# A change to a kernel

A Trainium2 kernel in raw Bass. Each change is traced through the code before it is run; then its result is given, and at the end why.

## The inputs

The reference program's inputs, by name, type and shape:

~~~text
x: float32 [2, 256, 256]
ctx_1024: float32 [2, 4096, 256]
mask_BxS2_bk0: bool [2, 4096]
mask_BxS2_ik0: int32 [2, 4096]
L0_xattn_Wq: float32 [256, 256]
L0_xattn_bq: float32 [256]
L0_xattn_Wk: float32 [256, 256]
L0_xattn_bk: float32 [256]
L0_xattn_Wv: float32 [256, 256]
L0_xattn_bv: float32 [256]
L0_xattn_Wo: float32 [256, 256]
L0_xattn_bo: float32 [256]
L0_attn_scale1: float32 [256]
L0_attn_scale2: float32 [256]
L0_attn_gamma: float32 [256]
L0_attn_qkv_w: float32 [768, 256]
L0_attn_proj_w: float32 [256, 256]
L0_attn_proj_b: float32 [256]
L0_attn_conv1_w: float32 [512, 256]
L0_attn_conv1_b: float32 [512]
L0_attn_conv2_w: float32 [256, 512]
L0_attn_conv2_b: float32 [256]
L0_ffn_w1_w: float32 [1024, 256]
L0_ffn_w1_s: float32 [1024]
L0_ffn_w2_w: float32 [1024, 256]
L0_ffn_w2_s: float32 [1024]
L0_ffn_h1_w: float32 [1024, 1024]
L0_ffn_h1_s: float32 [1024]
L0_ffn_h2_w: float32 [1024, 1024]
L0_ffn_h2_s: float32 [1024]
L0_ffn_w3_w: float32 [256, 1024]
L0_ffn_w3_s: float32 [256]
L1_xattn_Wq: float32 [256, 256]
L1_xattn_bq: float32 [256]
L1_xattn_Wk: float32 [256, 256]
L1_xattn_bk: float32 [256]
L1_xattn_Wv: float32 [256, 256]
L1_xattn_bv: float32 [256]
L1_attn_Wq: float32 [256, 256]
L1_attn_Wk: float32 [256, 256]
L1_attn_Wv: float32 [256, 256]
L1_attn_gamma: float32 [1]
L1_ffn_gate_w: float32 [8, 256]
L1_ffn_w_gate: float32 [8, 128, 256]
L1_ffn_w_up: float32 [8, 128, 256]
L1_ffn_w_down: float32 [8, 256, 128]
L2_xattn_Wq: float32 [256, 256]
L2_xattn_bq: float32 [256]
L2_xattn_Wk: float32 [256, 256]
L2_xattn_bk: float32 [256]
L2_xattn_Wv: float32 [256, 256]
L2_xattn_bv: float32 [256]
L2_attn_W_k: float32 [256, 256]
L2_attn_W_v: float32 [256, 256]
L2_attn_W_o: float32 [256, 256]
L2_ffn_router_w: float32 [256, 8]
L2_ffn_router_b: float32 [8]
L2_ffn_routed_w1: float32 [8, 256, 128]
L2_ffn_routed_w3: float32 [8, 256, 128]
L2_ffn_routed_w2: float32 [8, 128, 256]
L2_ffn_shared_w1: float32 [2, 256, 128]
L2_ffn_shared_w3: float32 [2, 256, 128]
L2_ffn_shared_w2: float32 [2, 128, 256]
L3_xattn_q_w: float32 [256, 256]
L3_xattn_q_b: float32 [256]
L3_xattn_k_w: float32 [256, 256]
L3_xattn_k_b: float32 [256]
L3_xattn_v_w: float32 [256, 256]
L3_xattn_v_b: float32 [256]
L3_attn_Wq: float32 [256, 256]
L3_attn_Wk: float32 [256, 256]
L3_attn_Wv: float32 [512, 256]
L3_attn_Wg: float32 [512, 256]
L3_attn_Wo: float32 [256, 512]
L3_attn_gnorm_w: float32 [128]
L3_ffn_wq: float32 [256, 256]
L3_ffn_bq: float32 [256]
L3_ffn_wk: float32 [256, 256]
L3_ffn_bk: float32 [256]
L3_ffn_wv: float32 [256, 256]
L3_ffn_bv: float32 [256]
L3_ffn_wo: float32 [256, 256]
L3_ffn_bo: float32 [256]
L3_ffn_ln1_g: float32 [256]
L3_ffn_ln1_b: float32 [256]
L3_ffn_ln2_g: float32 [256]
L3_ffn_ln2_b: float32 [256]
L3_ffn_wr: float32 [256, 8]
L3_ffn_w1: float32 [8, 256, 1024]
L3_ffn_b1: float32 [8, 1024]
L3_ffn_w2: float32 [8, 1024, 256]
L3_ffn_b2: float32 [8, 256]
~~~

## The kernel

This version passes the check below. Parts that the changes do not touch are left out, as marked.

~~~python
from contextlib import ExitStack
import numpy as np
import concourse.bass as bass
from concourse import mybir
ALU = mybir.AluOpType
ACT = mybir.ActivationFunctionType
F32 = mybir.dt.float32
BF16 = mybir.dt.bfloat16
U8 = mybir.dt.uint8
I32 = mybir.dt.int32
AX = mybir.AxisListType.X
T = 512
KEYS = 4096
BIG = float(2 ** 30)
PACK = {
    "c": [("ident", 128), ("triu", 128), ("iota8", 32), ("ones", 128)],
    "s0": [("Wq", 512), ("Wk", 512), ("Wv", 512), ("Wo", 512), ("bq", 2), ("bk", 2), ("bv", 2), ("bo", 256)],
    "s1": [("qkv", 1536), ("proj", 512), ("conv1", 1024), ("conv2", 1024), ("s1", 2), ("s2", 2),
           ("gamma", 256), ("pb", 256), ("c1b", 4), ("c2b", 256), ("bd16", 128)],
    "s2": [("w1", 2048), ("w2", 2048), ("w3", 2048), ("w1s", 8), ("w2s", 8), ("h1s", 8), ("h2s", 8), ("w3s", 256)],
    "s2h": [(f"h{i}", 1024) for i in range(16)],
    "s3": [("Wq", 512), ("Wk", 512), ("Wv", 512), ("bq", 2), ("bk", 2), ("bv", 256)],
    "s4": [("Wq", 512), ("Wk", 512), ("Wv", 512), ("gamma", 1)],
    "s5": [("gate", 16), ("esel", 1024)] + [(f"{k}{e}", 256) for e in range(8) for k in ("g", "u", "d")],
    "s6": [("Wq", 512), ("Wk", 512), ("Wv", 512), ("bq", 2), ("bk", 2), ("bv", 256)],
# ... lines 26 to 33 stand in the diff
            ("g1", 2), ("b1n", 2), ("g2", 2), ("b2n", 2), ("wr", 16), ("b1", 64), ("b2", 256), ("dsel", 128)],
    "s11e": [(f"{k}{e}", 2048) for e in range(8) for k in ("w1_", "w2_")],
}
def places():
    at, where, span = 0, {}, {}
    for stage, entries in PACK.items():
        start = at
        for name, cols in entries:
            where[stage, name] = (at - start, cols)
            at += cols
        span[stage] = (start, at - start)
    return where, span, at
WHERE, SPAN, TOTAL = places()
class Queue:
    def __init__(self, sem):
        self.sem, self.ops, self.n, self.seen, self.pending = sem, [], 0, {}, []
    def __call__(self, fn, *deps):
        need = {}
        for s, v in flat(deps) + self.pending:
            if v > max(self.seen.get(s, 0), need.get(s, 0)):
                need[s] = v
        self.pending = []
        self.seen.update(need)
        self.n += 1
        self.ops.append((list(need.items()), fn))
        return (self.sem, self.n)
    def now(self):
        return (self.sem, self.n)
# ... lines 62 to 66 left out
def flat(deps):
    out = []
    for d in deps:
        if d is None:
            continue
        if isinstance(d, list):
            out += flat(d)
        else:
            out.append(d)
    return out
class Ring:
    def __init__(self, slots):
        self.slots, self.free, self.i = slots, [None] * len(slots), 0
    def take(self):
        k = self.i % len(self.slots)
        self.i += 1
        return k, self.slots[k], self.free[k]
    def give(self, k, tok):
        self.free[k] = tok
def perceiver(nc, pack, x_in, ctx_n, ctx_t, mask0, mask1, out, only=(0, 99)):
    with ExitStack() as ctx:
        def sb(name, shape, dt=F32):
            return ctx.enter_context(nc.sbuf_tensor(name, shape, dt))
        PS = ctx.enter_context(nc.psum_tensor("PS", [128, 8, 512], F32))
        CT = sb("CT", [128, 2, 8192])
        CN = sb("CN", [128, 64, 256])
        X = sb("X", [128, 4, 256])
        H = sb("H", [128, 4, 256])
        HT = sb("HT", [128, 2, 512])
        CST = sb("CST", [128, SPAN["c"][1]])
        SM = sb("SM", [128, 1200])
        AR = sb("AR", [128, 15640])
        CNf = CN[:].rearrange("p a b -> p (a b)")
        CTf = CT[:].rearrange("p a b -> p (a b)")
        sems = {n: ctx.enter_context(nc.semaphore("s_" + n)) for n in ("pe", "dve", "act", "pool")}
        PE, DV, AC, PL = (Queue(sems[n]) for n in ("pe", "dve", "act", "pool"))
        V, A, G, TE = nc.vector, nc.scalar, nc.gpsimd, nc.tensor
        SP = []
        count = [0]
        def load(dst, src, *deps):
            count[0] += 1
            s = ctx.enter_context(nc.semaphore(f"d{count[0]}"))
            SP.append((flat(deps), dst, src, s))
            return (s, 16)
# ... lines 111 to 117 left out
        def sm(*shape):
            n = int(np.prod(shape))
            a = SM[:, sm_at[0]:sm_at[0] + n]
            sm_at[0] += n
            if len(shape) == 2:
                a = a.rearrange("p (a b) -> p a b", b=shape[1])
            if len(shape) == 3:
                a = a.rearrange("p (a b c) -> p a b c", b=shape[1], c=shape[2])
            return a
        def view(base, off, *shape):
            n = int(np.prod(shape))
            a = base[:, off:off + n]
            if len(shape) == 2:
                a = a.rearrange("p (a b) -> p a b", b=shape[1])
            if len(shape) == 3:
                a = a.rearrange("p (a b c) -> p a b c", b=shape[1], c=shape[2])
            if len(shape) == 4:
                a = a.rearrange("p (a b c d) -> p a b c d", b=shape[1], c=shape[2], d=shape[3])
            return a
# ... lines 137 to 144 left out
        def mat(a, kt):
            return a.rearrange("p (k o) -> p k o", k=kt)
        def tok(i):
            return slice(i * 128, i * 128 + 128)
        def mms(*jobs):
            def go():
                for o, l, r, a, z in jobs:
                    last = TE.matmul(o, l, r, start=a, stop=z, skip_group_check=True)
                return last
            return go
        def sum_jobs(o, pairs, first=True, final=True):
            n = len(pairs)
            return [(o, l, r, first and k == 0, final and k == n - 1) for k, (l, r) in enumerate(pairs)]
        cst, t_cst = weights("c", CST, 0)
        ident = cst["ident"]
        PB = Ring([0, 1, 2, 3, 4, 5])
        t_x = load(X[:], x_in.rearrange("b (i p) d -> p (b i) d", p=128))
        def bank():
            k, b, dep = PB.take()
            return k, PS[:, b, :], dep
        both = [0]
        def copy(o, i, *deps):
            both[0] ^= 1
            if both[0]:
                return DV(lambda: V.tensor_copy(o, i), *deps)
            return AC(lambda: A.copy(o, i), *deps)
        def to_T(src, dst, deps, post=None):
            ts = []
            for i in range(4):
                k, ps, free = bank()
                def go(i=i, ps=ps):
                    TE.transpose(ps[:, 0:128], src[:, i, 0:128], ident)
                    return TE.transpose(ps[:, 128:256], src[:, i, 128:256], ident)
                t = PE(go, free, deps[i], t_cst)
                if post is None:
                    t = copy(dst[:, :, tok(i)], ps[:, 0:256].rearrange("p (k t) -> p k t", k=2), t)
                    ts.append(t)
                    PB.give(k, t)
                else:
                    t = [post(dst[:, kt, tok(i)], ps[:, kt * 128:kt * 128 + 128], kt, t) for kt in range(2)]
                    ts.append(t)
                    PB.give(k, t)
            return ts
# ... lines 188 to 191 left out
        def norm_rows(src, dst, deps, eps=1e-5):
            st, mv, rs = sm(4, 6), sm(4, 2), sm(4)
            ts = []
            for i in range(4):
                t = DV(lambda i=i: V.bn_stats(st[:, i, :], src[:, i, :]), deps)
                ts.append(DV(lambda i=i: V.bn_aggr(mv[:, i, :], st[:, i, :]), t))
            t = rsqrt(rs, mv[:, :, 1], 1.0, eps, ts)
            return [DV(lambda i=i: V.tensor_scalar(dst[:, i, :], src[:, i, :], mv[:, i, 0:1], rs[:, i:i + 1],
                                                   ALU.subtract, ALU.mult), t) for i in range(4)]
# ... lines 201 to 207 left out
        def add_to_x(ps, i, n, t):
            v = X[:, i:i + n, :].rearrange("p a b -> p (a b)")
            return DV(lambda: V.tensor_tensor(v, ps, v, ALU.add), t)
        def add_row_x(row, *deps):
            return [PL(lambda i=i: G.tensor_tensor(X[:, i, :], X[:, i, :], row, ALU.add), *deps) for i in range(4)]
        def xattn(stage, W, t_w, scale, t_ct, t_cn, masks, last):
# ... lines 214 to 224 left out
                t = DV(lambda m=m, ps=ps: V.tensor_scalar(QT[:, m, :], ps, W["bq"][:, m:m + 1], scale,
                                                          ALU.add, ALU.mult), t)
# ... lines 227 to 279 left out
            for i in range(4):
# ... lines 281 to 283 left out
                O = PS[:, 6 + i % 2, 0:256]
                def turn(c, i=i):
                    k, ps, free = bank()
                    def go():
                        for y in range(4):
                            u = c * 4 + y
                            l = TE.transpose(ps[:, y * 128:y * 128 + 128], S[i % 2][:, u * 128:u * 128 + 128], ident)
                        return l
                    t = PE(go, free, t_s[i])
                    kk, pt, pfree = PTR.take()
# ... lines 294 to 297 left out
                for c in range(8):
                    kk, pt, t = nxt.pop(0)
                    if c + 2 < 8:
                        nxt.append(turn(c + 2))
                    jobs = [(O, pt[:, y * 128:y * 128 + 128], CN[:, b * 32 + c * 4 + y, :],
# ... lines 303 to 310 left out
            if "Wo" in W:
# ... lines 312 to 314 left out
                for m in range(2):
                    k, ps, free = bank()
                    t = PE(mms(*sum_jobs(ps, [(Wv[:, kt, tok(m)], OT[:, kt, :]) for kt in range(2)])), free, t_ot)
                    t = DV(lambda m=m, ps=ps: V.tensor_scalar(CX[:, m, :], ps, W["bv"][:, m:m + 1], None, ALU.add),
# ... lines 319 to 322 left out
            else:
                t_row = add_row_x(W["bv"], hs, t_w)
                src, Wf, tc = OT, Wv, t_ot
            for i in range(4):
                k, ps, free = bank()
                t = PE(mms(*sum_jobs(ps[:, 0:256], [(src[:, kt, tok(i)], Wf[:, kt, :]) for kt in range(2)])), free, tc)
                t = add_to_x(ps[:, 0:256], i, 1, [t, t_row[i]])
                PB.give(k, t)
        QN = HT
        OB = H
        t_x_now = [t_x]
        W0, t_w0 = weights("s0", AR, 12288)
        MB = view(AR, 10240, 2048).bitcast(BF16)
        MW = [view(AR, 4096, 1024).bitcast(I32), view(AR, 14600, 1024).bitcast(I32)]
        MU = [w.bitcast(U8) for w in MW]
        t_ct, t_cn = [], []
        t_mu = [load(MW[b], mask0[b:b + 1, :].partition_broadcast(128)) for b in range(2)]
        for q in range(4):
            t_ct.append(load(CT[:, :, q * 1024:q * 1024 + 1024], ctx_t[:, :, q * 1024:q * 1024 + 1024]))
        for q in range(2):
            t_cn.append(load(CN[:, q * 16:q * 16 + 16, :], ctx_n[:, q * 16:q * 16 + 16, :]))
        for q in range(4, 8):
            t_ct.append(load(CT[:, :, q * 1024:q * 1024 + 1024], ctx_t[:, :, q * 1024:q * 1024 + 1024]))
        for q in range(2, 4):
            t_cn.append(load(CN[:, q * 16:q * 16 + 16, :], ctx_n[:, q * 16:q * 16 + 16, :]))
        def bounds(b, *deps):
            return DV(lambda: V.tensor_scalar(MB, MU[b], 2 * BIG, -BIG, ALU.mult, ALU.add), t_mu[b], *deps)
        if only[0] <= 0 <= only[1]:
# ... lines 351 to 356 stand in the diff
            hs = norm_rows(X, H, None)
            Y, Z = view(AR, o, 4, 256), view(AR, o + 1024, 4, 256)
            ZT = HT
            OT = view(AR, o + 2048, 2, 512)
            QF = view(AR, o + 3072, 2, 512)
            KV = view(AR, o + 4096, 4, 512)
            HD = view(AR, o + 6144, 4, 512)
            KM = view(AR, o + 6144, 2, 2, 128)
            KS = view(AR, o + 6656, 2, 2, 128)
            tmp = view(AR, o + 7168, 2, 512)
            qkv, proj, conv1, conv2 = mat(W["qkv"], 2), mat(W["proj"], 2), mat(W["conv1"], 2), mat(W["conv2"], 4)
            def scaled(col):
                def post(dst, ps, kt, t):
                    return DV(lambda: V.tensor_scalar(dst, ps, col[:, kt:kt + 1], 16.0 + 1e-6, ALU.mult, ALU.mult),
                              t, t_w)
                return post
            rs = rms_rows(H, Z, Y, hs)
            t_zt = to_T(Z, ZT, rs, scaled(W["s1"]))
            t_qf = []
            for m in range(2):
                k, ps, free = bank()
                t = PE(mms(*sum_jobs(ps, [(qkv[:, kt, tok(m)], ZT[:, kt, :]) for kt in range(2)])), free, t_zt)
                t = AC(lambda m=m, ps=ps: A.activation(QF[:, m, :], ps, ACT.Square), t)
                PB.give(k, t)
                t_qf.append(AC(lambda m=m: A.activation(QF[:, m, :], QF[:, m, :], ACT.Exp, scale=-0.5), t))
            t_kv = []
            for i in range(4):
                k, ps, free = bank()
                t = PE(mms(*sum_jobs(ps, [(ZT[:, kt, tok(i)], qkv[:, kt, 256:768]) for kt in range(2)])), free, t_zt)
                t1 = AC(lambda i=i, ps=ps: A.activation(KV[:, i, 0:256], ps[:, 0:256], ACT.Square), t)
                t2 = DV(lambda i=i, ps=ps: V.tensor_copy(KV[:, i, 256:512], ps[:, 256:512]), t1)
                PB.give(k, [t1, t2])
                t_kv.append([t2, AC(lambda i=i: A.activation(KV[:, i, 0:256], KV[:, i, 0:256], ACT.Exp, scale=-0.5),
# ... lines 390 to 393 left out
            for b in range(2):
                for m in range(2):
                    k, ps, free = bank()
                    jobs = sum_jobs(ps[:, 0:128], [(KV[:, 2 * b + i, tok(m)], KV[:, 2 * b + i, 256 + m * 128:384 + m * 128])
# ... lines 398 to 400 left out
                    t1 = DV(lambda b=b, m=m, ps=ps: V.tensor_tensor(KM[:, b, m, :], ps[:, 0:128], W["bd16"], ALU.mult), t)
                    c = ksum[:, 2 * b + m:2 * b + m + 1]
                    t2 = DV(lambda c=c, ps=ps: V.tensor_copy(c, ps[:, 128:129]), t)
                    PB.give(k, [t1, t2])
                    t2 = DV(lambda b=b, m=m, c=c: V.tensor_scalar(KS[:, b, m, :], W["bd16"], c, None, ALU.mult), t2)
# ... lines 406 to 421 left out
                t = DV(lambda y=y, ps=ps: V.tensor_tensor(y, ps[:, 0:256], W["pb"], ALU.add), t)
# ... lines 423 to 498 left out
        def stage_4(f):
# ... lines 500 to 502 left out
            FT, GT = view(AR, 2048, 2, 512), view(AR, 3072, 2, 512)
            HV = view(AR, 4096, 4, 256)
            P, PT = view(AR, 5120, 4, 256), view(AR, 6144, 4, 256)
# ... lines 506 to 534 left out
                def go(i=i, ps=ps):
                    TE.transpose(ps[:, 0:128], P[:, i, 0:128], ident)
                    return TE.transpose(ps[:, 128:256], P[:, i, 128:256], ident)
# ... lines 538 to 577 left out
            def go():
                for i in range(4):
                    l = TE.transpose(ps[0:8, tok(i)], R[:, i, :], ident)
                return l
# ... lines 582 to 660 left out
        def heads_max(QA, kcols, nch, width, g, b, MX, NM, *deps):
            ts = []
            for i in range(2):
                tt = tok(2 * b + i)
                for c in range(nch):
                    for j in range(4):
                        r = slice(32 * j, 32 * j + 32)
                        k, ps, free = bank()
                        t = PE(mms((ps[:, 0:width], QA[r, g, tt], kcols(c)[r], True, True)), free, *deps)
                        t = DV(lambda i=i, j=j, c=c, ps=ps: V.tensor_reduce(MX[:, i, j, c:c + 1], ps[:, 0:width],
                                                                            AX, ALU.max), t, *deps)
                        PB.give(k, t)
                        ts.append(t)
            out_ts = []
            for i in range(2):
                nm = NM[:, i, :].rearrange("p (j r) -> p j r", j=4)[:, :, 16]
                out_ts.append(DV(lambda i=i, nm=nm: V.tensor_reduce(nm, MX[:, i, :, 0:nch], AX, ALU.max), ts))
            last_mm = PE.now()
            for i in range(2):
                k, ps, free = bank()
                t = PE(lambda i=i, ps=ps: TE.transpose(ps[:, 0:128], NM[:, i, :], ident), free, out_ts[i])
                q = QA[:, g, tok(2 * b + i)]
                t = DV(lambda q=q, ps=ps: V.tensor_tensor(q, ps[:, 0:128], q, ALU.add), t, last_mm)
                PB.give(k, t)
                out_ts[i] = t
            return out_ts
        def heads_mix(QA, krow, vrow, nkt, g, b, CTX, PTR, cb, *deps):
            C = PS[:, 6 + cb % 2, 0:256]
            pend = []
            def pv(kt, jj, kk, pt, t):
                jobs = []
                for y in range(2):
                    j = 2 * jj + y
                    h = 4 * g + j
                    jobs.append((C[32 * j:32 * j + 32, :], vrow(kt)[:, 17 * h:17 * h + 32], pt[:, y, :],
                                 kt == 0, kt == nkt - 1))
                t = PE(mms(*jobs), t, c_free[cb % 2])
                PTR.give(kk, t)
                return t
            for kt in range(nkt):
                for jj in range(2):
                    k, ps2, free = pair()
                    jobs = []
                    for y in range(2):
                        r = slice(32 * (2 * jj + y), 32 * (2 * jj + y) + 32)
                        jobs.append((ps2[:, y, 0:256], krow(kt)[r], QA[r, g, b * 256:b * 256 + 256], True, True))
                    t = PE(mms(*jobs), free, *deps)
                    kk, pt, pf = PTR.take()
                    t = AC(lambda ps2=ps2, pt=pt: A.activation(pt, ps2[:, :, 0:256], ACT.Exp), t, pf)
                    give_pair(k, t)
                    pend.append((kt, jj, kk, pt, t))
                    if len(pend) > 2:
                        pv(*pend.pop(0))
            while pend:
                t = pv(*pend.pop(0))
            t = DV(lambda: V.tensor_copy(CTX[:, g, b * 256:b * 256 + 256], C), t)
            c_free[cb % 2] = t
            return t
# ... lines 719 to 726 left out
        def heads_norm(CTX, RC, dsel, t_c):
            ts = []
            for g in range(4):
                k, ps, free = bank()
                t = PE(mms((ps, dsel, CTX[:, g, :], True, True)), free, t_c)
                t = DV(lambda g=g, ps=ps: V.reciprocal(RC[:, g % 2, :], ps), t)
                PB.give(k, t)
                ts.append(DV(lambda g=g: V.tensor_tensor(CTX[:, g, :], CTX[:, g, :], RC[:, g % 2, :], ALU.mult), t))
            return ts
        def values(W_, HTs, n, vrow, row, t_dep, t_ones):
            k, ps, free = bank()
            t = PE(mms(*sum_jobs(ps[:, 0:256], [(HTs[kt], W_[:, kt, :]) for kt in range(2)])), free, t_dep)
            o = vrow(n)[:, 0:272].rearrange("p (h r) -> p h r", r=17)[:, :, 0:16]
            p = ps[:, 0:256].rearrange("p (h r) -> p h r", r=16)
            if row is None:
                t = DV(lambda: V.tensor_copy(o, p), t, t_ones)
            else:
                t = DV(lambda: V.tensor_tensor(o, p, row.rearrange("p (h r) -> p h r", r=16), ALU.add), t, t_ones)
            PB.give(k, t)
            return t
        def stage_7(f):
# ... lines 748 to 752 left out
            QP, SQ = view(AR, o + 8832, 512), view(AR, o + 9344, 512)
            BD = view(AR, o + 8832, 4, 128)
            RC = view(AR, o + 7296, 2, 512)
            Wkp, Wk, Wvp, Wo = mat(W["Wkp"], 2), mat(W["Wk"], 2), mat(W["Wvp"], 2), mat(W["Wo"], 4)
            t_ones = PL(lambda: G.memset(VP, 1.0))
            t_ht = to_T(H, HT, norm_rows(X, H, None))
            t_a = []
            td = None
            for g in range(4):
                k, ps, free = bank()
                t = PE(mms(*sum_jobs(ps, [(Wkp[:, kt, tok(g)], HT[:, kt, :]) for kt in range(2)])), free, t_ht, t_w)
                t1 = DV(lambda ps=ps: V.tensor_copy(QP, ps), t, td)
                t2 = AC(lambda ps=ps: A.activation(SQ, ps, ACT.Square), t1, td)
# ... lines 766 to 769 left out
                ta = DV(lambda g=g, p=p1: V.scalar_tensor_tensor(out=KA[:, g, :], in0=p, scalar=W["c17"], in1=QP,
# ... lines 771 to 783 left out
            tv = [values(Wk, [HT[:, kt, tok(n)] for kt in range(2)], n, lambda n: VP[:, n, :], None, None, t_ones)
                  for n in range(4)]
            t_c = []
# ... lines 787 to 790 left out
            t_n = heads_norm(CTX, RC, W["dsel"], [t_c, PE.now()])
            AO = QA
            ts = []
            for g in range(4):
# ... lines 795 to 798 left out
                ts.append(t)
            for i in range(4):
                k, ps, free = bank()
                t = PE(mms(*sum_jobs(ps[:, 0:256], [(AO[:, g, tok(i)], Wo[:, g, :]) for g in range(4)])), free, ts)
                t = add_to_x(ps[:, 0:256], i, 1, t)
                PB.give(k, t)
            return fence()
        if only[0] <= 7 <= only[1]:
            f = stage_7(f)
        def stage_8(f):
            W, t_w = weights("s8", AR, 0, f)
            t_ht = to_T(H, HT, norm_rows(X, H, None))
            lg, t = logits8(mat(W["rw"], 2), W["rb"], t_ht, t_w)
            oh1, top, t1 = first_of_max(lg, t)
            l2, ex, R, den = sm(4, 8), sm(4, 8), sm(4, 8), sm(4)
            t = DV(lambda: V.tensor_scalar(l2, oh1, -3e38, None, ALU.mult), t1)
            t = DV(lambda: V.tensor_tensor(l2, l2, lg, ALU.add), t)
            oh2, _, t = first_of_max(l2, t)
            t = DV(lambda: V.tensor_tensor(oh2, oh2, oh1, ALU.add), t)
            t2 = DV(lambda: V.tensor_tensor(ex, lg, up8(top), ALU.subtract), t)
            t2 = AC(lambda: A.activation(ex, ex, ACT.Exp), t2)
            t = DV(lambda: V.tensor_tensor(R, ex, oh2, ALU.mult), t2, t)
            t = DV(lambda: V.tensor_reduce(den, R, AX, ALU.add), t)
            t = DV(lambda: V.reciprocal(den, den), t)
            t = DV(lambda: V.tensor_tensor(R, R, up8(den), ALU.mult), t)
            RT = AR[0:8, 9000:9512]
            t = rows8(R, RT, t)
            experts(W, 10, 8, RT, t, t_ht, 9600, False)
            return fence()
        if only[0] <= 8 <= only[1]:
            f = stage_8(f)
# ... lines 830 to 887 stand in the diff
        def stage_10(f):
            W, t_w = weights("s10", AR, 0, f)
            B0 = CNf
            RQ, RK = view(B0, 0, 2, 512), view(B0, 1024, 2, 512)
            VV, GG, OO = view(B0, 2048, 4, 512), view(B0, 4096, 4, 512), view(B0, 6144, 4, 512)
            AT = view(B0, 8192, 8, 512)
            OT = view(B0, 12288, 4, 512)
            tA, tB = view(B0, 14336, 512), view(B0, 14848, 512)
            t_ht = to_T(H, HT, norm_rows(X, H, None))
            cos = W["cos"].unsqueeze(1).to_broadcast([128, 2, 256])
            sin = W["sin"].unsqueeze(1).to_broadcast([128, 2, 256])
            ts, td = [], None
            for (a, s, dst, sc) in (("Wq", "Wqs", RQ, 0.125), ("Wk", "Wks", RK, 1.0)):
                wa, ws = mat(W[a], 2), mat(W[s], 2)
                for m in range(2):
                    k1, p1, f1 = bank()
                    k2, p2, f2 = bank()
                    t1 = PE(mms(*sum_jobs(p1, [(wa[:, kt, tok(m)], HT[:, kt, :]) for kt in range(2)])), f1, t_ht, t_w)
                    t2 = PE(mms(*sum_jobs(p2, [(ws[:, kt, tok(m)], HT[:, kt, :]) for kt in range(2)])), f2)
                    v2 = lambda p: p.rearrange("p (b t) -> p b t", b=2)
                    t1 = DV(lambda p=p1: V.tensor_tensor(v2(tA), v2(p), cos, ALU.mult), t1, td)
                    PB.give(k1, t1)
                    t2 = DV(lambda p=p2: V.tensor_tensor(v2(tB), v2(p), sin, ALU.mult), t2, td)
                    PB.give(k2, t2)
                    t = DV(lambda: V.tensor_tensor(tA, tA, tB, ALU.add), t1, t2)
                    td = DV(lambda m=m, dst=dst, sc=sc: V.tensor_scalar(dst[:, m, :], tA, sc, None, ALU.mult), t)
                    ts.append(td)
            tv, tg = [], []
            wv, wg = mat(W["Wv"], 2), mat(W["Wg"], 2)
            for i in range(4):
                k, ps, free = bank()
                t = PE(mms(*sum_jobs(ps, [(HT[:, kt, tok(i)], wv[:, kt, :]) for kt in range(2)])), free)
# ... lines 920 to 930 left out
            for b in range(2):
                for h in range(4):
# ... lines 933 to 935 left out
                    jobs = [(ps[:, j * 256:j * 256 + 256], RK[r, h // 2, tok(2 * b + j)], q, True, True)
# ... lines 937 to 944 left out
            for i in range(4):
                b, l = i // 2, i % 2
                k, ps, free = bank()
                jobs = []
# ... lines 949 to 956 left out
                tq = []
# ... lines 958 to 961 left out
                t2 = rsqrt(rr[:, i, :], ss[:, i, :], 1.0 / 128, 1e-5, tq)
# ... lines 963 to 970 left out
                def go(i=i, ps=ps):
                    for h in range(4):
                        z = TE.transpose(ps[:, tok(h)], OO[:, i, tok(h)], ident)
                    return z
# ... lines 975 to 987 left out
        def stage_11(f):
            ER = Ring([view(CTf, 4096 * k, 4096) for k in range(4)])
# ... lines 990 to 1005 left out
            ACC = view(B0, 11264, 4, 256)
            GT = B0[0:8, 12288:12800]
# ... lines 1008 to 1053 left out
            t_p = DV(lambda: V.tensor_tensor(pr, pr, up8(den), ALU.mult), t1)
# ... lines 1055 to 1093 left out
            for e in range(8):
# ... lines 1095 to 1110 left out
                for i in range(4):
                    k, ps, free = bank()
                    t = PE(mms(*sum_jobs(ps[:, 0:256], [(hh[:, m, tok(i)], w2[:, m, :]) for m in range(8)])), free, th)
                    t2 = DV(lambda i=i, e=e, ps=ps: V.scalar_tensor_tensor(
# ... lines 1115 to 1129 left out
        s_out = ctx.enter_context(nc.semaphore("s_out"))
        block = ctx.enter_context(nc.Block())
        @block.sync
        def _(eng):
            for deps, dst, src, s in SP:
                for ds, v in deps:
                    eng.wait_ge(ds, v)
                eng.dma_start(dst, src).then_inc(s, 16)
            for ds, v in f:
                eng.wait_ge(ds, v)
            eng.dma_start(out.rearrange("b (i p) d -> p (b i) d", p=128), X[:]).then_inc(s_out, 16)
# ... lines 1141 to 1151 left out
        def _(eng):
            PL.emit(eng)
def _rows_to_partitions(w):
    w = np.asarray(w)
    k = w.shape[0] // 128
    return np.ascontiguousarray(w.reshape(k, 128, -1).transpose(1, 0, 2)).reshape(128, -1)
def _col(v):
    return np.ascontiguousarray(np.asarray(v).reshape(-1, 128).T)
def _row(v, times=1):
    v = np.tile(np.asarray(v), times)
    return np.broadcast_to(v[None, :], (128, v.size))
def _pad_out(w):
    w = np.asarray(w)
    o = np.zeros((w.shape[0], 16, 32), np.float32)
    o[:, :, :16] = w.reshape(w.shape[0], 16, 16)
    return o.reshape(w.shape[0], 512)
def _pad_in(w):
    w = np.asarray(w)
    o = np.zeros((16, 32, w.shape[1]), np.float32)
    o[:, :16] = w.reshape(16, 16, w.shape[1])
    return _rows_to_partitions(o.reshape(512, w.shape[1]))
def _pad_col(v, at, value):
    o = np.zeros((16, 32), np.float32)
    o[:, :16] = np.asarray(v).reshape(16, 16)
    o[:, at] = value
    return _col(o.reshape(512))
def _constants():
    c = {}
    c["ident"] = np.eye(128, dtype=np.float32)
    c["triu"] = np.triu(np.ones((128, 128), np.float32))
    c["iota8"] = _row(np.arange(8, 0, -1).astype(np.float32), 4)
    c["ones"] = np.ones((128, 128), np.float32)
# ... lines 1184 to 1205 stand in the diff
    c["esel"] = esel.reshape(128, 1024)
    inv = (1.0 / np.float32(10000.0) ** (np.arange(0, 64, 2, dtype=np.float32) / np.float32(64))).astype(np.float32)
    ang = (np.arange(256, dtype=np.float32)[None, :] * inv[:, None]).astype(np.float32)
    cos, sin = np.cos(ang).astype(np.float32), np.sin(ang).astype(np.float32)
    c["cos"] = np.concatenate([cos, cos, cos, cos])
    c["sin"] = np.concatenate([-sin, sin, -sin, sin])
    gam = (1.0 - np.exp2(-5.0 - np.arange(4, dtype=np.float32))).astype(np.float32)
    d = np.arange(256)[None, :] - np.arange(256)[:, None]
    dec = np.where(d[None] >= 0, gam[:, None, None].astype(np.float64) ** np.maximum(d, 0)[None], 0.0)
    c["decay"] = np.ascontiguousarray(dec.reshape(4, 2, 128, 256).transpose(2, 1, 0, 3)).reshape(128, 2048).astype(np.float32)
    return c
def _pack(a):
    R = _rows_to_partitions
    c = _constants()
    g = {}
    def put(stage, **kw):
        for k, v in kw.items():
            g[stage, k] = v
    L = "L0_xattn_"
    put("s0", Wq=R(a[L + "Wq"]), Wk=R(a[L + "Wk"].T), Wv=R(a[L + "Wv"]), Wo=R(a[L + "Wo"]), bq=_col(a[L + "bq"]),
        bk=_col(a[L + "bk"]), bv=_col(a[L + "bv"]), bo=_row(a[L + "bo"]))
    L = "L0_attn_"
    put("s1", qkv=R(a[L + "qkv_w"].T), proj=R(a[L + "proj_w"].T), conv1=R(a[L + "conv1_w"].T),
        conv2=R(a[L + "conv2_w"].T), s1=_col(a[L + "scale1"]), s2=_col(a[L + "scale2"]), gamma=_row(a[L + "gamma"]),
        pb=_row(a[L + "proj_b"]), c1b=_col(a[L + "conv1_b"]), c2b=_row(a[L + "conv2_b"]))
    L = "L0_ffn_"
    put("s2", w1=R(a[L + "w1_w"].T), w2=R(a[L + "w2_w"].T), w3=R(a[L + "w3_w"].T), w1s=_col(a[L + "w1_s"]),
        w2s=_col(a[L + "w2_s"]), h1s=_col(a[L + "h1_s"]), h2s=_col(a[L + "h2_s"]), w3s=_row(a[L + "w3_s"]))
    for l, n in enumerate(("h1_w", "h2_w")):
        w = a[L + n].T
        for m in range(8):
            g["s2h", f"h{8 * l + m}"] = R(w[:, m * 128:m * 128 + 128])
    for st, L in (("s3", "L1_xattn_"), ("s6", "L2_xattn_")):
        put(st, Wq=R(a[L + "Wq"].T), Wk=R(a[L + "Wk"]), Wv=R(a[L + "Wv"].T), bq=_col(a[L + "bq"]),
            bk=_col(a[L + "bk"]), bv=_row(a[L + "bv"]))
    L = "L1_attn_"
    put("s4", Wq=R(a[L + "Wq"].T), Wk=R(a[L + "Wk"].T), Wv=R(a[L + "Wv"].T),
        gamma=np.broadcast_to(a[L + "gamma"].reshape(1, 1), (128, 1)))
    L = "L1_ffn_"
    put("s5", gate=R(a[L + "gate_w"].T))
    for e in range(8):
        put("s5", **{f"g{e}": R(a[L + "w_gate"][e].T), f"u{e}": R(a[L + "w_up"][e].T), f"d{e}": a[L + "w_down"][e].T})
    L = "L2_attn_"
    put("s7", Wkp=R(_pad_out(a[L + "W_k"].T)), Wk=R(a[L + "W_k"].T), Wvp=R(_pad_out(a[L + "W_v"].T)),
        Wo=_pad_in(a[L + "W_o"].T))
    L = "L2_ffn_"
    put("s8", rw=R(a[L + "router_w"]), rb=_row(a[L + "router_b"], 4))
    for e in range(10):
# ... lines 1254 to 1261 stand in the diff
    put("s10", Wq=R(a[L + "Wq"].T), Wqs=R(swap(a[L + "Wq"]).T), Wk=R(a[L + "Wk"].T), Wks=R(swap(a[L + "Wk"]).T),
        Wv=R(a[L + "Wv"].T), Wg=R(a[L + "Wg"].T), Wo=R(a[L + "Wo"].T), gn=_row(a[L + "gnorm_w"]))
    L = "L3_ffn_"
    b2 = np.zeros((128, 256), np.float32)
    b2[:8] = a[L + "b2"]
    put("s11", Wq=R(_pad_out(a[L + "wq"])), Wk=R(_pad_out(a[L + "wk"])), Wv=R(a[L + "wv"]), Wo=_pad_in(a[L + "wo"]),
        bq=_pad_col(a[L + "bq"], 17, 0.0), bk=_pad_col(a[L + "bk"], 16, -1.0), bv=_row(a[L + "bv"]), bo=_row(a[L + "bo"]),
        g1=_col(a[L + "ln1_g"]), b1n=_col(a[L + "ln1_b"]), g2=_col(a[L + "ln2_g"]), b2n=_col(a[L + "ln2_b"]),
        wr=R(a[L + "wr"]), b1=_col(a[L + "b1"].reshape(-1)), b2=b2)
    for e in range(8):
        put("s11e", **{f"w1_{e}": R(a[L + "w1"][e]), f"w2_{e}": R(a[L + "w2"][e])})
    out = np.empty((128, TOTAL), np.float32)
    for stage, entries in PACK.items():
        for name, cols in entries:
            o, _ = WHERE[stage, name]
            v = g[stage, name] if (stage, name) in g else c[name]
            s = SPAN[stage][0] + o
            assert v.shape == (128, cols), (stage, name, v.shape, cols)
            out[:, s:s + cols] = v
    return out
def build(nc, arrays, only=(0, 99)):
    args = [nc.dram_tensor(n, a.shape, mybir.dt.from_np(a.dtype), kind="ExternalInput").ap()
            for n, a in arrays.items()]
    out = nc.dram_tensor("out_dram", (2, 256, 256), F32, kind="ExternalOutput").ap()
    perceiver(nc, *args, out, only=only)
def lay_out(inputs):
    a = {k: np.asarray(v) for k, v in inputs.items()}
    ctxt = a["ctx_1024"].reshape(8192, 256)
    return {
        "pack": _pack(a),
        "x_in": np.ascontiguousarray(a["x"]),
        "ctx_n": np.ascontiguousarray(ctxt.reshape(64, 128, 256).transpose(1, 0, 2)),
# ... lines 1294 to 1305 left out
~~~

## The check

Each version is built for the chip and then run in the instruction-level simulator with its race detector on. The run must end, and the outputs must be finite and agree with the reference within bounds. A version can fail by a data race, a semaphore race, a deadlock, NaN or inf, wrong values, a read of memory that it has not written, or a refusal by the build. The simulator fills memory that was never written with NaN and refuses most reads of bytes that still belong to an earlier tile.

## Change 1, to the kernel above

~~~diff
--- before.py
+++ after.py
@@ -26,8 +26,7 @@
     "s7": [("Wkp", 1024), ("Wk", 512), ("Wvp", 1024), ("Wo", 1024), ("bd32", 128), ("sel16", 128),
            ("sel17", 128), ("dsel", 128), ("c16", 1), ("c17", 1), ("half", 1)],
     "s8": [("rw", 16), ("rb", 32), ("esel", 1024)] + [(f"{k}{e}", 256) for e in range(10) for k in ("g", "u", "d")],
-    "s9": [("Wq", 1024), ("Wk", 1024), ("Wv", 512), ("bq", 4), ("bk", 4), ("bv", 256), ("dsel", 128),
-           ("selc", 1024), ("e17", 128)],
+    "s9": [("Wq", 512), ("Wk", 512), ("Wv", 512), ("bq", 2), ("bk", 2), ("bv", 256), ("sum17", 17)],
     "s10": [("Wq", 512), ("Wqs", 512), ("Wk", 512), ("Wks", 512), ("Wv", 1024), ("Wg", 1024), ("Wo", 1024),
             ("gn", 128), ("cos", 256), ("sin", 256), ("decay", 2048)],
     "s11": [("Wq", 1024), ("Wk", 1024), ("Wv", 512), ("Wo", 1024), ("bq", 4), ("bk", 4), ("bv", 256), ("bo", 256),
@@ -351,6 +350,10 @@
             xattn("s0", W0, t_w0, 1.0 / 16, t_ct, t_cn,
                   [MB, bounds(0), lambda d: bounds(1, d)], None)
         f = fence()
+        if only[0] > 0:
+            f = f + flat([t_x, t_w0, t_cst, t_mu, t_ct, t_cn])
+            for q in (PE, DV, AC, PL):
+                q.pending = list(f)
         def stage_1(f):
             W, t_w = weights("s1", AR, 0, f)
             o = SPAN["s1"][1]
@@ -830,58 +833,226 @@
         def stage_9(f):
             W, t_w = weights("s9", AR, 0, f)
             o = SPAN["s9"][1]
-            QA, CTX = view(AR, o, 4, 512), view(AR, o + 2048, 4, 512)
-            PTR = Ring([view(AR, o + 4096 + 512 * k, 2, 256) for k in range(3)])
-            MX, NM = view(AR, o + 5632, 2, 4, 8), view(AR, o + 5696, 2, 128)
-            RC = view(AR, o + 4096, 2, 512)
+            ROWS = (0, 0, 0, 1, 1, 2)
+            COLS = (0, 1, 2, 0, 1, 0)
             VP = view(CNf, 0, 32, 288)
-            KA = view(CNf, 9216, KEYS)
-            mr = AR[0:1, o + 5952:o + 5952 + KEYS]
+            KSL = [view(CNf, 9216 + 2048 * k, 2048).bitcast(BF16) for k in range(3)]
+            KSL.append(view(AR, o, 2048).bitcast(BF16))
+            o += 2048
+            QS = view(AR, o, 4096).bitcast(BF16).rearrange("p (h t) -> p h t", h=16)
+            o += 4096
+            QP = view(AR, o, 1536).bitcast(BF16).rearrange("p (s m t) -> p s m t", s=3, m=2)
+            o += 1536
+            PTR = Ring([view(AR, o + 1024 * k, 4, 256) for k in range(3)])
+            KST = Ring([view(AR, o + 1536 * k, 1536).bitcast(BF16).rearrange("p (s t) -> p s t", s=3)
+                        for k in range(2)])
+            o += 3072
+            RT = Ring([view(AR, o + 512 * k, 512) for k in range(2)])
+            CXR = Ring([view(AR, o + 1024 + 256 * k, 256) for k in range(2)])
+            o += 1536
+            MM = view(AR, o, 256).bitcast(BF16).rearrange("p (a i r) -> p a i r", a=2, i=2)
+            MI = view(AR, o + 256, 64).bitcast(I32)
+            MB = view(AR, o + 320, 32).bitcast(BF16)
+            IDB = view(AR, o + 352, 64).bitcast(BF16)
+            assert o + 416 <= 15640
             Wq, Wk, Wv = mat(W["Wq"], 2), mat(W["Wk"], 2), mat(W["Wv"], 2)
-            t_ones = [PL(lambda: G.memset(VP, 1.0)), PL(lambda: G.memset(NM, 0.0))]
-            t_ht = to_T(H, HT, norm_rows(X, H, None))
-            t_q = []
-            for g in range(4):
-                k, ps, free = bank()
-                t = PE(mms(*sum_jobs(ps, [(Wq[:, kt, tok(g)], HT[:, kt, :]) for kt in range(2)])), free, t_ht, t_w)
-                t = DV(lambda g=g, ps=ps: V.tensor_scalar(QA[:, g, :], ps, W["bq"][:, g:g + 1], 0.25,
-                                                          ALU.add, ALU.mult), t)
-                PB.give(k, t)
-                t_q.append(t)
-            t_c = []
-            n = 0
+            kd = nc.dram_tensor("k_parts", (3, 2, 256, KEYS), BF16, kind="Internal").ap()
+            qd = nc.dram_tensor("q_parts", (3, 256, 512), BF16, kind="Internal").ap()
+            md = nc.dram_tensor("mask_row", (2, KEYS), BF16, kind="Internal").ap()
+            t_mi = load(MI.rearrange("p (b t) -> p b t", b=2), mask1.rearrange("b (p t) -> p b t", p=128), f)
+            t_mb = DV(lambda: V.tensor_scalar(MB, MI, 0.0, -1e30, ALU.is_gt, ALU.mult), t_mi)
+            t_md = load(md.rearrange("b (p t) -> p b t", p=128), MB.rearrange("p (b t) -> p b t", b=2), t_mb)
+            t_idb = DV(lambda: V.tensor_copy(IDB, ident))
+            t_init = [PL(lambda: G.memset(VP, 1.0)), DV(lambda: V.memset(MM, 0.0))]
+            t_init.append(DV(lambda: V.memset(MM[:, :, :, 96], 1.0), t_init[1]))
+            t_rows = [DV(lambda: V.memset(QS[96:99], 0.0))]
+            t_rows.append(DV(lambda: V.memset(QS[96:97], 1.0), t_rows[0]))
+            for ks in KSL:
+                t_rows.append(DV(lambda ks=ks: V.memset(ks[96:99], -1.0)))
+            def split(x, parts, bias, scale, t, *deps):
+                rk, r, rf = RT.take()
+                ta = DV(lambda: V.tensor_scalar(r, x, bias, scale, ALU.add, ALU.mult), t, rf)
+                t1 = AC(lambda: A.copy(parts[0], r), ta, *deps)
+                t2 = DV(lambda: V.tensor_tensor(r, r, parts[0], ALU.subtract), t1)
+                t3 = AC(lambda: A.copy(parts[1], r), t2, *deps)
+                t4 = PL(lambda: G.tensor_tensor(parts[2], r, parts[1], ALU.subtract), t3, *deps)
+                RT.give(rk, t4)
+                return ta, [t1, t3, t4]
+            t_kd = {}
             for b in range(2):
-                t_mr = load(mr.bitcast(I32), mask1[b:b + 1, :], f, PE.now() if b else None)
-                t_mr = DV(lambda: V.tensor_scalar(mr, mr.bitcast(I32), 0.0, -1e30, ALU.is_gt, ALU.mult), t_mr)
-                ctx_of = lambda n, b=b: [CT[:, kt, b * KEYS + n * 128:b * KEYS + n * 128 + 128] for kt in range(2)]
-                tv = [values(Wv, ctx_of(m), m, lambda m: VP[:, m, :], W["bv"], [PE.now(), t_w], t_ones) if not b else
-                      values(Wv, ctx_of(m), m, lambda m: VP[:, m, :], W["bv"], None, PE_end) for m in range(32)]
-                for g in range(4):
-                    before = PE.now()
-                    tk = []
-                    for c in range(8):
-                        k, ps, free = bank()
-                        jobs = sum_jobs(ps, [(Wk[:, kt, tok(g)], CT[:, kt, b * KEYS + c * 512:b * KEYS + c * 512 + 512])
-                                             for kt in range(2)], final=False)
-                        jobs.append((ps, W["e17"][0:1, :], mr[:, c * 512:c * 512 + 512], False, True))
-                        t = PE(mms(*jobs), free, t_mr)
-                        t = AC(lambda c=c, ps=ps, g=g: A.activation(KA[:, c * 512:c * 512 + 512], ps, ACT.Identity,
-                                                                    bias=W["bk"][:, g:g + 1]), t, before)
-                        PB.give(k, t)
-                        tk.append(t)
-                    t_m = heads_max(QA, lambda c: KA[:, c * 512:c * 512 + 512], 8, 512, g, b, MX, NM,
-                                    tk, t_q, t_ones, before)
-                    t_c.append(heads_mix(QA, lambda kt: KA[:, kt * 128:kt * 128 + 128],
-                                         lambda kt: VP[:, kt, :], 32, g, b, CTX, PTR, n, t_m, tv, tk))
-                    n += 1
-                PE_end = PE.now()
-            t_n = heads_norm(CTX, RC, W["dsel"], [t_c, PE.now()])
-            selc = mat(W["selc"], 4)
-            for i in range(4):
-                k, ps, free = bank()
-                t = PE(mms(*sum_jobs(ps[:, 0:256], [(CTX[:, g, tok(i)], selc[:, g, :]) for g in range(4)])), free, t_n)
-                t = add_to_x(ps[:, 0:256], i, 1, t)
-                PB.give(k, t)
+                for m in range(2):
+                    for c in range(4):
+                        sk, st, sf = KST.take()
+                        ts = []
+                        for y in range(2):
+                            s0 = b * KEYS + c * 1024 + y * 512
+                            k, ps, free = bank()
+                            t = PE(mms(*sum_jobs(ps, [(Wk[:, kt, tok(m)], CT[:, kt, s0:s0 + 512])
+                                                      for kt in range(2)])), free, t_w)
+                            ta, tt = split(ps, [st[:, s, y * 512:y * 512 + 512] for s in range(3)],
+                                           W["bk"][:, m:m + 1], 1.0, t, sf)
+                            PB.give(k, ta)
+                            ts += tt
+                        t = load(kd[:, b, m * 128:m * 128 + 128, c * 1024:c * 1024 + 1024].rearrange("s p t -> p s t"),
+                                 st, ts)
+                        KST.give(sk, t)
+                        t_kd.setdefault((b, m), []).append(t)
+            t_stage = KST.free
+            hs = norm_rows(X, H, None)
+            t_ht = to_T(H, HT, hs)
+            tq = []
+            for m in range(2):
+                k, ps, free = bank()
+                t = PE(mms(*sum_jobs(ps, [(Wq[:, kt, tok(m)], HT[:, kt, :]) for kt in range(2)])), free, t_ht)
+                ta, tt = split(ps, [QP[:, s, m, :] for s in range(3)], W["bq"][:, m:m + 1], 0.25, t)
+                PB.give(k, ta)
+                tq += tt
+            t = [load(qd[s].rearrange("(m p) t -> p m t", p=128), QP[:, s], tq) for s in range(3)]
+            t_qs = [load(QS[16 * r:16 * r + 16], qd[s].rearrange("(h d) t -> d h t", d=16), t)
+                    for r, s in enumerate(COLS)]
+            def values_of(b, n, *deps):
+                s0 = b * KEYS + n * 128
+                return values(Wv, [CT[:, kt, s0:s0 + 128] for kt in range(2)], n, lambda n: VP[:, n, :], W["bv"],
+                              list(deps), t_init)
+            ksem = [ctx.enter_context(nc.semaphore(f"ks{k}")) for k in range(4)]
+            kuse = [0, 0, 0, 0]
+            t_ks = {}
+            heads = [(b, h) for b in range(2) for h in range(16)]
+            def fetch(n, *deps):
+                b, h = heads[n]
+                k = n % 4
+                for r, s in enumerate(ROWS):
+                    SP.append((flat([t_kd[b, h // 8], t_rows, list(deps)]), KSL[k][16 * r:16 * r + 16],
+                               kd[s, b, 16 * h:16 * h + 16, :], ksem[k]))
+                SP.append((flat([t_md, t_rows]), KSL[k][96:97], md[b:b + 1, :], ksem[k]))
+                kuse[k] += 1
+                t_ks[n] = (ksem[k], 16 * 7 * kuse[k])
+            for n in range(4):
+                fetch(n)
+            t_v = [values_of(0, n) for n in range(32)]
+            MX, mxs = sm(2, 2, 8), sm(2, 2)
+            P1 = Ring([0, 1])
+            P1.free = [PB.free[0], PB.free[1]]
+            ST = Ring([2, 4])
+            ST.free = [[PB.free[2], PB.free[3]], [PB.free[4], PB.free[5]]]
+            CB = Ring([6, 7])
+            t_red, t_aux, t_st = {}, {}, {}
+            mm_free = [None, None]
+            def best(n, u):
+                b, h = heads[n]
+                i, c = u // 8, u % 8
+                k, bk, free = P1.take()
+                ps = PS[:, bk, :]
+                t = PE(mms((ps, QS[0:97, h, tok(2 * b + i)], KSL[n % 4][0:97, c * 512:c * 512 + 512], True, True)),
+                       free, t_ks[n], t_qs, t_rows)
+                t = DV(lambda: V.tensor_reduce(MX[:, n % 2, i, c:c + 1], ps, AX, ALU.max), t, t_red.get((n - 2, "all")))
+                P1.give(k, t)
+                t_red.setdefault(n, []).append(t)
+            def best_rows(n):
+                b, h = heads[n]
+                a = n % 2
+                m = mxs[:, a, :]
+                t = DV(lambda: V.tensor_reduce(m, MX[:, a], AX, ALU.max), t_red[n])
+                t_red[n, "all"] = t
+                t = DV(lambda: V.tensor_copy(MM[:, a, :, 97], m), t, t_init, mm_free[a])
+                t = DV(lambda: V.tensor_tensor(MM[:, a, :, 98], m, MM[:, a, :, 97], ALU.subtract), t)
+                k, bk, free = P1.take()
+                pb = PS[:, bk, 0:128].bitcast(BF16)
+                def go():
+                    TE.transpose(pb[:, 0:128], MM[:, a, 0, :], IDB)
+                    return TE.transpose(pb[:, 128:256], MM[:, a, 1, :], IDB)
+                t = PE(go, free, t, t_idb)
+                mm_free[a] = t
+                t = DV(lambda: V.tensor_copy(QS[96:99, h, b * 256:b * 256 + 256], pb[96:99, :]), t)
+                P1.give(k, t)
+                t_aux[n] = t
+            def finish_head(n, cb, ck, t):
+                b, h = heads[n]
+                C = PS[:, cb, 0:256]
+                xk, cx, xf = CXR.take()
+                t = AC(lambda: A.copy(cx, C), t, xf)
+                CB.give(ck, t)
+                k, bk, free = P1.take()
+                ps = PS[:, bk, 0:34].rearrange("p (i r) -> p i r", i=2)
+                t = PE(mms(*[(ps[:, i, :], cx[:, tok(i)], W["sum17"], True, True) for i in range(2)]), free, t)
+                CXR.give(xk, t)
+                ri = sm(2)
+                t = DV(lambda: V.reciprocal(ri, ps[:, :, 16]), t)
+                for i in range(2):
+                    x = X[:, 2 * b + i, 16 * h:16 * h + 16]
+                    t = DV(lambda i=i, x=x: V.scalar_tensor_tensor(out=x, in0=ps[:, i, 0:16], scalar=ri[:, i:i + 1],
+                                                                   in1=x, op0=ALU.mult, op1=ALU.add), t, hs)
+                P1.give(k, t)
+            for n in range(2):
+                for u in range(16):
+                    best(n, u)
+            best_rows(0)
+            pend = []
+            late = None
+            def mix(n, s, kk, pt, t, cb, ck, cf):
+                h = heads[n][1]
+                jobs = [(PS[32 * y:32 * y + 32, cb, 0:256], VP[:, 4 * s + y, 17 * h:17 * h + 32], pt[:, y, :],
+                         s == 0, s == 7) for y in range(4)]
+                t = PE(mms(*jobs), t, cf, t_v)
+                PTR.give(kk, t)
+                return t
+            for n in range(32):
+                b, h = heads[n]
+                if n == 16:
+                    while pend:
+                        args = pend.pop(0)
+                        t = mix(*args)
+                        if args[1] == 7:
+                            finish_head(args[0], args[5], args[6], t)
+                    over = PE.now()
+                    t_v = []
+                    for m in range(32):
+                        k, bk, free = P1.take()
+                        ps = PS[:, bk, 0:256]
+                        s0 = KEYS + m * 128
+                        t = PE(mms(*sum_jobs(ps, [(CT[:, kt, s0:s0 + 128], Wv[:, kt, :]) for kt in range(2)])), free)
+                        ov = VP[:, m, 0:272].rearrange("p (h r) -> p h r", r=17)[:, :, 0:16]
+                        t = DV(lambda ov=ov, ps=ps: V.tensor_tensor(
+                            ov, ps.rearrange("p (h r) -> p h r", r=16),
+                            W["bv"].rearrange("p (h r) -> p h r", r=16), ALU.add), t, over)
+                        P1.give(k, t)
+                        t_v.append(t)
+                ck, cb, cf = CB.take()
+                for s in range(8):
+                    k, bk, free = ST.take()
+                    jobs = [(PS[:, bk + y // 2, (y % 2) * 256:(y % 2) * 256 + 256],
+                             KSL[n % 4][0:99, (4 * s + y) * 128:(4 * s + y) * 128 + 128],
+                             QS[0:99, h, b * 256:b * 256 + 256], True, True) for y in range(4)]
+                    t = PE(mms(*jobs), free, t_aux[n])
+                    st = t
+                    kk, pt, pf = PTR.take()
+                    t = AC(lambda bk=bk, pt=pt: A.activation(
+                        pt, PS[:, bk:bk + 2, :].rearrange("p a (c q) -> p (a c) q", c=2), ACT.Exp), t, pf, t_stage)
+                    ST.give(k, t)
+                    pend.append((n, s, kk, pt, t, cb, ck, cf))
+                    if n + 2 < 32:
+                        best(n + 2, 2 * s)
+                        best(n + 2, 2 * s + 1)
+                    if s == 1 and n + 1 < 32:
+                        best_rows(n + 1)
+                    if late and s == 2:
+                        finish_head(*late)
+                        late = None
+                    if len(pend) > 2:
+                        args = pend.pop(0)
+                        t = mix(*args)
+                        if args[1] == 7:
+                            late = (args[0], args[5], args[6], t)
+                if n + 4 < 32:
+                    fetch(n + 4, st)
+            while pend:
+                args = pend.pop(0)
+                t = mix(*args)
+                if args[1] == 7:
+                    if late:
+                        finish_head(*late)
+                    late = (args[0], args[5], args[6], t)
+            finish_head(*late)
             return fence()
         if only[0] <= 9 <= only[1]:
             f = stage_9(f)
@@ -1184,22 +1355,16 @@
     c["bd16"] = np.kron(np.eye(8), np.ones((16, 16))).astype(np.float32)
     c["bd32"] = np.kron(np.eye(4), np.ones((32, 32))).astype(np.float32)
     s16, s17, ds = (np.zeros((128, 128), np.float32) for _ in range(3))
-    selc = np.zeros((128, 4, 256), np.float32)
     for j in range(4):
         s16[32 * j:32 * j + 16, 32 * j + 16] = -0.25
         s17[32 * j:32 * j + 16, 32 * j + 17] = -0.25
         ds[32 * j + 16, 32 * j:32 * j + 32] = 1.0
-        for g in range(4):
-            for d in range(16):
-                selc[32 * j + d, g, (4 * g + j) * 16 + d] = 1.0
-    c["sel16"], c["sel17"], c["dsel"], c["selc"] = s16, s17, ds, selc.reshape(128, 1024)
+    c["sel16"], c["sel17"], c["dsel"] = s16, s17, ds
     p = np.arange(128) % 32
     c["c16"] = (p == 16).astype(np.float32)[:, None]
     c["c17"] = (p == 17).astype(np.float32)[:, None]
     c["half"] = np.full((128, 1), 0.5, np.float32)
-    e17 = np.zeros((128, 128), np.float32)
-    e17[0] = p == 17
-    c["e17"] = e17
+    c["sum17"] = (p[:, None] == np.arange(17)[None, :]).astype(np.float32)
     esel = np.zeros((128, 8, 128), np.float32)
     for e in range(8):
         esel[e, e, :] = 1.0
@@ -1254,8 +1419,8 @@
         k, n = ("routed", e) if e < 8 else ("shared", e - 8)
         put("s8", **{f"g{e}": R(a[f"{L}{k}_w1"][n]), f"u{e}": R(a[f"{L}{k}_w3"][n]), f"d{e}": a[f"{L}{k}_w2"][n]})
     L = "L3_xattn_"
-    put("s9", Wq=R(_pad_out(a[L + "q_w"].T)), Wk=R(_pad_out(a[L + "k_w"].T)), Wv=R(a[L + "v_w"].T),
-        bq=_pad_col(a[L + "q_b"], 17, 4.0), bk=_pad_col(a[L + "k_b"], 16, -1.0), bv=_row(a[L + "v_b"]))
+    put("s9", Wq=R(a[L + "q_w"].T), Wk=R(a[L + "k_w"].T), Wv=R(a[L + "v_w"].T), bq=_col(a[L + "q_b"]),
+        bk=_col(a[L + "k_b"]), bv=_row(a[L + "v_b"]))
     L = "L3_attn_"
     def swap(w):
         return np.ascontiguousarray(w.reshape(4, 2, 32, 256)[:, ::-1]).reshape(256, 256)
~~~

### Trace

1. Hunks in order.
- PACK: "s9" becomes Wq, Wk, Wv of 512 columns each, bq 2, bk 2, bv 256, "sum17" 17.
- After stage 0: for `only[0] > 0`, `f` and each `pending` gain the initial load tokens.
- `stage_9`: new AR and CNf views, DRAM tensors `k_parts`, `q_parts`, `mask_row`, semaphores `ks0..ks3`, rings P1 (banks 0, 1), ST (2-3, 4-5), CB (6, 7), and a pipeline over 32 heads.
- Constants: `selc`, `e17` go and `sum17` comes.
- `_pack`: s9 weights unpadded.

2. Space. The s9 span is 1536+2+2+256+17 = 1813. AR grows 1813 → 3861 (KSL[3]) → 7957 (QS) → 9493 (QP) → 12565 (PTR/KST) → 14101 (RT, CXR) → 14517, below 15640. The AR tensor keeps its size. In CNf, VP takes 9216 and three KSL slots of 2048 end at 15360, under 16384. Bitcast counts: QS 8192 = 16·512, QP 3072 = 3·2·512, KST 3072 = 3·1024, MM 512 = 2·2·128, IDB 128. All fit.

3. SM use: MX 32, mxs 4, 32 pieces of `ri` at 2 each, plus the old 36 of `norm_rows`. That is 100 extra of 1200. Whether `sm_at` is reset stands in lines left out, so this sum cannot be formed.

4. Does `split` order its engines? `ta` on DVE writes r after `rf`; ACT writes parts[0]; DVE subtracts after t1; ACT writes parts[1] after t2; Pool writes parts[2] after t3. The ring is freed with t4, which lies behind every reader of r. Pool's operands are all SBUF; PSUM is read only by `ta`, and the bank is given back with `ta`. For KST, `sf` reaches both ACT copies and the Pool operation, and the store waits `ts` from both halves. Legal and ordered.

5. KST and PTR share bytes. The first exps carry `t_stage`, the list `KST.free` with the last store of each slot; earlier stores of a slot were waited through `sf`. That alias is guarded.

6. DRAM. `kd` gets 16 stores. `fetch` waits `t_kd[b, h // 8]`, four chunk tokens covering rows 128m..128m+127, hence rows 16h..16h+15. `qd` is read by `t_qs` with all three store tokens. `md` is read with `t_md`. The Trainium skill page on DMA engines says a DMA reading another's output needs the first one's completion semaphore; each read here has it.

7. Can the shared `ksem[k]` be met wrongly? Seven DMAs add 112, and the wait is 112·kuse, the whole sum. The danger is increments of the next round before the wait. Head 0: PE waits ks0 ≥ 112 in `best(0, 0)`, the scores follow, and `fetch(4, st)` has SP wait for the last score. The mask-row entry has no `deps`, yet it follows six entries on the in-order SP stream, whose `wait_ge` on `st` already passed. Head 4 then waits 224, and head 28 waits 896. No partial count is used.

8. Does that refetch overwrite bytes still read? `best(n)` on this slot ran two heads earlier on PE, and the scores of n end with `st`. Matmuls complete in program order. Rows 97 and 98 stay at -1.0 from `t_rows`; row 96 is rewritten by the mask DMA, ordered after `t_rows`. Fetch 4 is recorded at the end of n=0, and `best(4, ...)` comes at n=2, so `t_ks[4]` exists. The last fetch is 31, at n=27.

9. QS rows. Rows 0-95 come from six loads of 16 partitions; rows 96-98 are memset to 0, then row 96 to 1.0 with its dependency. `best` reads 0:97 and waits `t_qs, t_rows`. `best_rows` rewrites 96:99 for its own head and batch columns after `t_red[n]`, 16 reductions each behind its matmul. The scores read 0:99 after `t_aux[n]`. Nothing is read unwritten: 97 and 98 hold hi and lo of the maximum, and K holds -1 there. Engine starts are partition 96, a quadrant start.

10. The transpose: `MM[:, a, 0, :]` and IDB are both bf16, and the output is the bf16 bitcast of 128 fp32 columns, each 128 bf16 wide, aligned and even. Engines read bf16 PSUM legally. `MM` column writes wait `t_init` and `mm_free[a]`. IDB reads `ident` on DVE without `t_cst`; DVE's first op here carries the fence, and PE had waited `t_cst`. The body of `fence` is left out, but its tokens are what earlier stages lean on as well; with `only[0] > 0` the hunk adds `t_cst`.

11. Pipeline by hand. Before n=0: `best` for heads 0 and 1, `best_rows(0)`. n=0, s=0: ST banks 2-3, PTR 0. s=1: banks 4-5, PTR 1, `best_rows(1)`. s=2: banks 2-3 after exp 0, PTR 2, pend reaches 3 and s=0 is mixed, returning PTR 0 before s=3 takes it. After s=7 pend holds 6 and 7. At n=1, s=1 pops 7 and sets `late`; s=2 finishes head 0 and gives CB 0, before n=2 takes it. `t_red[0, "all"]` exists before `best(2, 0)`, which reuses MX parity 0.

12. n=16: pend holds 6 and 7 of head 15; both are mixed, and `finish_head` frees bank 7. `over = PE.now()` precedes every new VP write, so no old V is overwritten early; `t_v` is rebound and `mix` reads the new list. The ones columns are untouched. `best_rows(16)` ran at n=15. Last trip, n=31: pend drains, `late` becomes (31, ...), and the final `finish_head(*late)` runs. Head 30 finished at s=2.

13. PSUM accumulation in `mix`: four products go to partitions 32y..32y+31 of one bank, start at s=0, stop at s=7. Is another start clearing them? The zero region is bank × quadrant by the Trainium skill's PSUM page; each quadrant has one open group, and the next head uses the other bank. Scores and `sum17` outputs put two start=True matmuls in one bank, but none accumulates further.

14. Values. C row 32y+d sums key tiles 4s+y; `sum17` adds the four quadrants for d=0..16, with 16 the denominator. Rows 17-31 are finite (VP was memset to 1.0, and 17·15+32 = 287 ≤ 288) and meet zeros. ROWS/COLS pair (0,0),(0,1),(0,2),(1,0),(1,1),(2,0), enough for near-fp32 scores. The query scale is (x+bq)·0.25. The rounding of the maximum is common to numerator and denominator. X slot 2b+i and columns 16h match the layout, and the adds wait `hs`.

15. Closures: the loop lambdas bind `bk`, `pt`, `ov`, `ps`, `i`, `x`, `ks`; the helpers' own locals are not rebound. Local `MB` does not touch the one `bounds` uses. `mms` takes its arguments at once.

16. Semaphores: 27 loads plus 4 replace 2, 29 more. The prior total rests partly on omitted lines, but the printed loads suggest below the limit.

17. Weighing: no fault was reached. The remaining risks are SM capacity and the semaphore count, neither of which can be summed. The riskiest access is the K slot refill, closed by `fetch(n + 4, st)` together with SP's in-order waits. The forecast is a pass.

Verdict before the run: it passes the check (chance of passing: 80 in 100).

### Result

The version passed the check.

## Why change 1 passed

A near version failed with a data race:

~~~text
RaceCondition: Serialization hazard (Pool instruction with Q7 core 6 writing SBUF partitions 96-111 then Pool instruction with Q7 core 0 writing SBUF partitions 96-111): the earlier instruction is Pool instruction #21 and engine Pool is only synchronized with Pool instructions through #20 when the current instruction issues; two Q7 cores both reading, or both writing, the same 16 SBUF partitions at the same time can corrupt data and hang the Pool engine (seen on trn2 hardware). Make the Pool engine wait for the earlier instruction's completion before it issues the current one.
Earlier instruction:
[cut]
~~~

From that version to this one:

~~~diff
--- before.py
+++ after.py
@@ -864,10 +864,10 @@
             t_md = load(md.rearrange("b (p t) -> p b t", p=128), MB.rearrange("p (b t) -> p b t", b=2), t_mb)
             t_idb = DV(lambda: V.tensor_copy(IDB, ident))
-            t_init = [PL(lambda: G.memset(VP, 1.0)), PL(lambda: G.memset(MM, 0.0))]
-            t_init.append(PL(lambda: G.memset(MM[:, :, :, 96], 1.0), t_init[1]))
-            t_rows = [PL(lambda: G.memset(QS[96:99], 0.0))]
-            t_rows.append(PL(lambda: G.memset(QS[96:97], 1.0), t_rows[0]))
+            t_init = [PL(lambda: G.memset(VP, 1.0)), DV(lambda: V.memset(MM, 0.0))]
+            t_init.append(DV(lambda: V.memset(MM[:, :, :, 96], 1.0), t_init[1]))
+            t_rows = [DV(lambda: V.memset(QS[96:99], 0.0))]
+            t_rows.append(DV(lambda: V.memset(QS[96:97], 1.0), t_rows[0]))
             for ks in KSL:
-                t_rows.append(PL(lambda ks=ks: G.memset(ks[96:99], -1.0)))
+                t_rows.append(DV(lambda ks=ks: V.memset(ks[96:99], -1.0)))
             def split(x, parts, bias, scale, t, *deps):
                 rk, r, rf = RT.take()
@@ -1005,6 +1005,4 @@
                         if args[1] == 7:
                             finish_head(args[0], args[5], args[6], t)
-                    PB.free[0:2] = P1.free
-                    PB.i = 0
                     over = PE.now()
                     t_v = []
~~~

The place most easily broken is Pool's start partition. The message gives the rule: two Q7 cores writing the same 16 partitions need a completion wait between the Pool instructions. Cores count from the operand's start partition. The Trainium skill's GPSIMD page adds that consecutive Pool instructions are no barrier between cores.

In the near version `G.memset(MM[:, :, :, 96], 1.0)` starts at partition 0, so core 6 writes partitions 96-111. Next comes `G.memset(QS[96:99], 0.0)`, with no dependency: its core 0 writes in that same group. The bytes differ, but the partitions do not. The message names no tensors. Likely #21 is the MM column memset, because its wait on `t_init[1]` explains "through #20", and the QS memset is the later one.

Here `V.memset(QS[96:99], 0.0)`, `V.memset(QS[96:97], 1.0)` and `V.memset(ks[96:99], -1.0)` run on the Vector engine, as do both MM memsets. The Pool operations left in the stage are `G.memset(VP, 1.0)` and `G.tensor_tensor(parts[2], r, parts[1], ALU.subtract)`. Both span 128 partitions from 0, so each core keeps its own 16. The `t_rows[0]` and `t_init[1]` dependencies remain for the overlapping Vector writes.

On a chip. No chip run of this version is shown, and a pass in the simulator leaves that open.

The trace in hindsight. The forecast was right. Steps 4 and 9 came nearest to the deciding point. Step 4 says "Pool's operands are all SBUF" and orders `split`, but does not ask which cores serve which partitions. Step 9 closes on "Engine starts are partition 96, a quadrant start" without noting that keeping these memsets off Pool is what matters. Recounted: 14517 columns, 100 extra in SM, 112 per fetch, 896 for head 28, and 27 + 4 - 2 = 29 more semaphores all agree. Steps 3, 10 and 16 rested partly on left-out lines. The pass settles, for this build, the doubts on SM capacity and semaphore count.

To carry over. When a small initialisation starting at a partition other than 0 is placed on Pool beside full-height Pool operations, map the cores from each operand's start partition and look for a completion wait wherever different cores meet the same 16 partitions, even if the bytes differ.
